# A change to a kernel

A Trainium2 kernel in Tile for eight cores. Each change is traced through the code before it is run; then its result is given, and at the end why.

## The inputs

From the reference program:

~~~python
kernel_name = 'mk_macaron_d1_jaxref_r4_e671de'
_drawn_inputs = setup_float32
def setup_float32(seed: int=0):
    np.random.seed(seed)
    _w = jnp.asarray
    def _L0_attn_setup():
        import jax, jax.numpy as jnp
        import numpy as np
        EMB, HEADS = (256, 16)
        S = EMB // HEADS
        key = jax.random.key(0)
        ks = jax.random.split(key, 7)
        b, t = (2, 512)
        sc = 0.02
        return {'x': jax.random.normal(ks[0], (b, t, EMB), jnp.float32), 'W_down': jax.random.normal(ks[1], (EMB, EMB), jnp.float32) * sc, 'tokeys': jax.random.normal(ks[2], (HEADS, S, S), jnp.float32) * sc, 'toqueries': jax.random.normal(ks[3], (HEADS, S, S), jnp.float32) * sc, 'tovalues': jax.random.normal(ks[4], (HEADS, S, S), jnp.float32) * sc, 'W_unify': jax.random.normal(ks[5], (EMB, EMB), jnp.float32) * sc, 'b_unify': jax.random.normal(ks[6], (EMB,), jnp.float32) * sc}
    _L0_attn_in = _L0_attn_setup()
    def _L0_ffn_setup():
        import jax, jax.numpy as jnp
        import numpy as np
        E = 8
        C = 320
        D = 256
        H = 1024
        B, S = (4, 512)
        key = jax.random.key(0)
        ks = jax.random.split(key, 12)
        sc = 0.02
        return {'input': jax.random.normal(ks[0], (B, S, D), jnp.float32), 'router_w': jax.random.normal(ks[1], (D, E), jnp.float32) * sc, 'router_b': jnp.zeros((E,), jnp.float32), 'w1': jax.random.normal(ks[2], (E, D, H), jnp.float32) * sc, 'b1': jnp.zeros((E, H), jnp.float32), 'w2': jax.random.normal(ks[3], (E, H, D), jnp.float32) * sc, 'b2': jnp.zeros((E, D), jnp.float32), 'ow1': jax.random.normal(ks[4], (D, H), jnp.float32) * sc, 'ob1': jnp.zeros((H,), jnp.float32), 'ow2': jax.random.normal(ks[5], (H, D), jnp.float32) * sc, 'ob2': jnp.zeros((D,), jnp.float32)}
    _L0_ffn_in = _L0_ffn_setup()
    _d = {'L0_attn_x': _L0_attn_in['x'], 'L0_attn_W_down': _L0_attn_in['W_down'], 'L0_attn_tokeys': _L0_attn_in['tokeys'], 'L0_attn_toqueries': _L0_attn_in['toqueries'], 'L0_attn_tovalues': _L0_attn_in['tovalues'], 'L0_attn_W_unify': _L0_attn_in['W_unify'], 'L0_attn_b_unify': _L0_attn_in['b_unify'], 'L0_ffn_router_w': _L0_ffn_in['router_w'], 'L0_ffn_router_b': _L0_ffn_in['router_b'], 'L0_ffn_w1': _L0_ffn_in['w1'], 'L0_ffn_b1': _L0_ffn_in['b1'], 'L0_ffn_w2': _L0_ffn_in['w2'], 'L0_ffn_b2': _L0_ffn_in['b2'], 'L0_ffn_ow1': _L0_ffn_in['ow1'], 'L0_ffn_ob1': _L0_ffn_in['ob1'], 'L0_ffn_ow2': _L0_ffn_in['ow2'], 'L0_ffn_ob2': _L0_ffn_in['ob2']}
    _x0 = _d['L0_attn_x']
    _d['L0_attn_x'] = jax.random.normal(jax.random.fold_in(jax.random.key(0), 1), (8, 1024, 256), dtype=_x0.dtype)
    del _x0
    return _d
def setup_float32(seed=0):
    import zlib
    import numpy as np
    out = dict(_drawn_inputs(seed))
    spreads = {'L0_ffn_router_b': (0.0, 0.1),
     'L0_ffn_b1': (0.0, 0.285),
     'L0_ffn_b2': (0.0, 0.1),
     'L0_ffn_ob1': (0.0, 0.1),
     'L0_ffn_ob2': (0.0, 0.1)}
    factors = {'L0_attn_W_down': 8.0,
     'L0_attn_tokeys': 8.0,
     'L0_attn_toqueries': 8.0,
     'L0_attn_tovalues': 8.0,
     'L0_attn_W_unify': 8.0,
     'L0_attn_b_unify': 7.205}
    for name, (base, spread) in spreads.items():
        noise = np.random.default_rng([zlib.crc32(name.encode()), seed]).standard_normal(out[name].shape)
        drawn = base * np.exp(spread * noise) if base else spread * noise
        out[name] = jnp.asarray(drawn.astype(out[name].dtype))
    for name, factor in factors.items():
        out[name] = (out[name] * factor).astype(out[name].dtype)
    return out
def setup_inputs():
    return {k: jnp.asarray(v).astype(jnp.bfloat16) for k, v in setup_float32(0).items()}
~~~

## The kernel

This version passes the check below. Parts that the changes do not touch are left out, as marked.

~~~python
import contextlib
from concourse import mybir
import concourse.bass as bass
from concourse.masks import make_identity, make_upper_triangular
from concourse.kernels.custom_comms.mesh import (
    tile_mesh_allgather_device,
    tile_mesh_alltoall_device,
    tile_mesh_reducescatter_device,
)
F32 = mybir.dt.float32
BF = mybir.dt.bfloat16
U32 = mybir.dt.uint32
I32 = mybir.dt.int32
AF = mybir.ActivationFunctionType
ALU = mybir.AluOpType
AX = mybir.AxisListType
ET = mybir.EngineType
GROUPS = [list(range(8))]
CAP = 320
YS = 384
PIECES = ((0, 3), (192, 2))
BIG = 100000.0
CORES = ("core_a", "core_b", "hbm")
ORDER = [7, 0, 1, 2, 3, 4, 5, 6]
EARLY1, LATE1 = [0, 1, 2, 3, 4, 5, 6], [7]
ROUNDS2, LATE2 = [[0, 1, 2, 3, 4]], [5, 6, 7]
FORCE_LATE = -1
FORCE_BAD = -1
def input_shard_spec():
    return {
        "L0_attn_x": (None, CORES, None),
        "L0_attn_W_down": (None, CORES),
        "L0_attn_tokeys": (CORES, None, None),
        "L0_attn_toqueries": (CORES, None, None),
        "L0_attn_tovalues": (CORES, None, None),
    }
def kernel(tc, ins, outs):
# ... lines 38 to 40 left out
    V, G, A, T, SY = nc.vector, nc.gpsimd, nc.scalar, nc.tensor, nc.sync
    es = contextlib.ExitStack()
    with es:
        sb = es.enter_context(tc.sbuf_pool(name="sb", bufs=1))
        wk = es.enter_context(tc.sbuf_pool(name="wk", bufs=2))
        pp = es.enter_context(tc.sbuf_pool(name="pp", bufs=3))
        dr = es.enter_context(tc.tile_pool(name="dr", bufs=1, space=bass.MemoryType.DRAM))
        psS = es.enter_context(tc.psum_pool(name="psS", bufs=2))
        psO = es.enter_context(tc.psum_pool(name="psO", bufs=1))
        psB = es.enter_context(tc.psum_pool(name="psB", bufs=3))
        es.enter_context(tc.manual_schedule())
        xt = sb.tile([128, 8, 256], BF, name="xt")
        for b0 in (6, 0, 2, 4):
            SY.dma_start(out=xt[:, b0 : b0 + 2, :], in_=x[b0 : b0 + 2, :, :].rearrange("b p f -> p b f"))
        rw = sb.tile([128, 2, 8], BF, name="rw")
        A.dma_start(out=rw[:], in_=ins["L0_ffn_router_w"][:, :].rearrange("(k p) e -> p k e", p=128))
        rb = sb.tile([128, 8], BF, name="rb")
        A.dma_start(out=rb[:], in_=ins["L0_ffn_router_b"][:].partition_broadcast(128))
        bT = sb.tile([72, 128], BF, name="bT")
        A.dma_start(out=bT[0:8, :], in_=ins["L0_ffn_ob1"][:].rearrange("(m p) -> m p", p=128))
        A.dma_start(out=bT[8:72, :], in_=ins["L0_ffn_b1"][:, :].rearrange("e (m p) -> (e m) p", p=128))
        ow1 = sb.tile([128, 2, 1024], BF, name="ow1")
        SY.dma_start(out=ow1[:], in_=ins["L0_ffn_ow1"][:, :].rearrange("(k p) h -> p k h", p=128))
        wd = sb.tile([128, 2, 32], BF, name="wd")
        A.dma_start(out=wd[:], in_=ins["L0_attn_W_down"][:, :].rearrange("(k p) c -> p k c", p=128))
        tqk = sb.tile([16, 3, 2, 16], BF, name="tqk")
        for t, nm in enumerate(("L0_attn_toqueries", "L0_attn_tokeys", "L0_attn_tovalues")):
            A.dma_start(out=tqk[:, t, :, :], in_=ins[nm][:, :, :].rearrange("h i k -> i h k"))
        ob2 = sb.tile([128, 256], BF, name="ob2")
        ow2 = sb.tile([128, 8, 256], BF, name="ow2")
        SY.dma_start(out=ow2[:], in_=ins["L0_ffn_ow2"][:, :].rearrange("(m p) f -> p m f", p=128))
        SY.dma_start(out=ob2[:], in_=ins["L0_ffn_ob2"][:].partition_broadcast(128))
        zero = sb.tile([128, 1280], BF, name="zero")
        G.memset(zero[:], 0.0)
        def make_contrib(tag, q=None):
            c = dr.tile([8 * CAP, 256], BF, name="contrib" + tag)
            cv = c[:].rearrange("(g a p) f -> g p a f", p=128, a=5)
            for g in range(4):
                (q or SY).dma_start(out=cv[g], in_=zero[:].rearrange("p (a f) -> p a f", f=256))
            return c
        contrib1 = make_contrib("1")
        bu = sb.tile([128, 256], BF, name="bu")
        SY.dma_start(out=bu[:], in_=ins["L0_attn_b_unify"][:].partition_broadcast(128))
        pid_s = SY.partition_id()
        w1 = sb.tile([128, 2, 1024], BF, name="w1")
        SY.dma_start(out=w1[:], in_=ins["L0_ffn_w1"][bass.ds(pid_s, 1), :, :].rearrange("o (k p) h -> p (o k) h", p=128))
        w2 = sb.tile([128, 8, 256], BF, name="w2")
        SY.dma_start(out=w2[:], in_=ins["L0_ffn_w2"][bass.ds(pid_s, 1), :, :].rearrange("o (m p) f -> p (o m) f", p=128))
        b2 = sb.tile([128, 256], BF, name="b2")
        SY.dma_start(out=b2[:], in_=ins["L0_ffn_b2"][bass.ds(pid_s, 1), :].rearrange("o f -> (o f)").partition_broadcast(128))
        wu = sb.tile([128, 2, 256], BF, name="wu")
        for r in range(8):
            SY.dma_start(out=wu[16 * r : 16 * r + 16, :, :], in_=ins["L0_attn_W_unify"][32 * r : 32 * r + 32, :].rearrange("(h i) f -> i h f", h=2))
        mhalf = sb.tile([128, 8], F32, name="mhalf")
        V.memset(mhalf[:], -0.5)
        warm = sb.tile([128, 8], F32, name="warm")
        A.activation(warm[:], mhalf[:], AF.Exp)
        idf = sb.tile([128, 128], F32, name="idf")
        make_identity(nc, idf[:])
        idb = sb.tile([128, 128], BF, name="idb")
        V.tensor_copy(idb[:], idf[:])
        trf = sb.tile([128, 128], F32, name="trf")
        make_upper_triangular(nc, trf[:], val=1.0, diag=True)
        trb = sb.tile([128, 128], BF, name="trb")
        V.tensor_copy(trb[:], trf[:])
        onesb = sb.tile([128, 1], BF, name="onesb")
        V.memset(onesb[:], 1.0)
        onesf = sb.tile([128, 128], F32, name="onesf")
        V.memset(onesf[:], 1.0)
        m1 = sb.tile([64, 8, 8], F32, name="m1")
        G.memset(m1[:], 1.0)
        G.affine_select(out=m1[:], in_=m1[:], pattern=[[-8, 8], [0, 8]], base=0, channel_multiplier=1, compare_op=ALU.is_ge, fill=0.0)
        G.affine_select(out=m1[:], in_=m1[:], pattern=[[8, 8], [1, 8]], base=0, channel_multiplier=-1, compare_op=ALU.is_gt, fill=0.0)
        pid = V.partition_id()
        v16 = sb.tile([64, 16], F32, name="v16")
        V.memset(v16[:, 0:8], 1.0)
        V.memset(v16[:, 8:16], 0.0)
        lt = sb.tile([64, 8], F32, name="lt")
        V.tensor_copy(lt[:], v16[:, bass.ds(8 - pid, 8)])
        wtie = sb.tile([128, 8, 8], F32, name="wtie")
        eoffc = sb.tile([128, 8, 8], F32, name="eoffc")
        eoffy = sb.tile([128, 8, 8], F32, name="eoffy")
# ... lines 123 to 126 left out
        bigt = sb.tile([128, 8, 8], F32, name="bigt")
        G.memset(bigt[:], BIG)
        lm = {}
        for tag, first in (("1", LATE1[0]), ("2", LATE2[0])):
            lm[tag] = sb.tile([64, 8], F32, name="lm" + tag)
            V.tensor_reduce(out=lm[tag][:, 0:1], in_=idf[0:64, 0:64].rearrange("p (e b) -> p e b", e=8)[:, :, first:8], axis=AX.XY, op=ALU.add)
        oh1 = sb.tile([128, 8, 8], BF, name="oh1")
        oh2 = sb.tile([128, 8, 8], BF, name="oh2")
        G.memset(oh2[:], 0.0)
        gmx = sb.tile([128, 8, 2, 1], F32, name="gmx")
        gmn = sb.tile([128, 8, 2, 1], F32, name="gmn")
        G.memset(gmx[:], 1.0)
        G.memset(gmn[:], 1.0)
        vas = []
        for i in range(2):
            va = sb.tile([128, 8, 2, 32], BF, name="va%d" % i)
            G.memset(va[:], 1.0)
            vas.append(va)
        bias = sb.tile([128, 72], F32, name="bias")
        bown = sb.tile([128, 8], F32, name="bown")
        ob2h = sb.tile([128, 256], F32, name="ob2h")
        b2h = sb.tile([128, 256], F32, name="b2h")
        xn = sb.tile([128, 8, 256], BF, name="xn")
        xnT = sb.tile([128, 2, 8, 128], BF, name="xnT")
        z1 = sb.tile([128, 8, 256], BF, name="z1")
        x1 = sb.tile([128, 8, 256], F32, name="x1")
        x1u = sb.tile([128, 8, 256], F32, name="x1u")
        x2 = sb.tile([128, 8, 256], F32, name="x2")
        xn2 = sb.tile([128, 8, 256], BF, name="xn2")
        xn2T = sb.tile([128, 2, 8, 128], BF, name="xn2T")
        z2 = sb.tile([128, 8, 256], BF, name="z2")
        wq = sb.tile([128, 2, 2, 64], BF, name="wq")
        wkk = sb.tile([128, 2, 2, 64], BF, name="wkk")
        wv = sb.tile([128, 2, 2, 16], BF, name="wv")
        tasks = []
        now = [0]
        phase = ["head"]
        done = set()
        def spawn(prio, gen, delay=0):
            tasks.append([prio, gen, now[0] + delay])
        def start(prio, gen):
            _, delay = next(gen)
            spawn(prio, gen, delay)
        def run(s, credit):
            now[0] = s
            tasks.sort(key=lambda t: t[0])
            n = 0
            while n < len(tasks):
                t = tasks[n]
                while credit > 0 and t[2] <= s:
                    try:
                        cost, delay = next(t[1])
# ... lines 179 to 183 left out
                n += 1
            tasks[:] = [t for t in tasks if t[1] is not None]
            return credit
        def until(cond):
            while not cond():
                yield 0, 1
        held_banks = [0]
        def grab(most=2):
            yield from until(lambda: held_banks[0] < most)
            held_banks[0] += 1
        def drop():
            held_banks[0] -= 1
        def drain(gen):
            for _ in gen:
                pass
        def ln_stats(tiles, src):
            n = len(tiles)
            st = wk.tile([128, n, 6], F32, name="st%d" % n, bufs=4)
            mv = wk.tile([128, n, 2], F32, name="mv%d" % n, bufs=4)
            for j, b in enumerate(tiles):
                V.bn_stats(st[:, j, :], src(b))
                V.bn_aggr(mv[:, j, :], st[:, j, :])
            rs = wk.tile([128, n], F32, name="rs%d" % n, bufs=4)
            G.tensor_scalar(rs[:], mv[:, :, 1], 1e-5, None, op0=ALU.add)
            G.tensor_tensor(out=rs[:], in0=rs[:], in1=mhalf[:, 0:n], op=ALU.pow)
            return lambda j, b, dst: V.tensor_scalar(dst, src(b), mv[:, j, 0:1], rs[:, j : j + 1], op0=ALU.subtract, op1=ALU.mult)
        def front():
            pairs = ([6, 7], [0, 1], [2, 3], [4, 5])
            mvs, rss, nms, pts = [], [], [], []
            def stats(n):
                st = wk.tile([128, 2, 6], F32, name="st2", bufs=4)
                mv = wk.tile([128, 2, 2], F32, name="mv2", bufs=4)
                for j, b in enumerate(pairs[n]):
                    V.bn_stats(st[:, j, :], xt[:, b, :])
                for j, b in enumerate(pairs[n]):
                    V.bn_aggr(mv[:, j, :], st[:, j, :])
                rs = wk.tile([128, 2], F32, name="rs2", bufs=4)
                G.tensor_scalar(rs[:], mv[:, :, 1], 1e-5, None, op0=ALU.add)
                G.tensor_tensor(out=rs[:], in0=rs[:], in1=mhalf[:, 0:2], op=ALU.pow)
                mvs.append(mv)
                rss.append(rs)
            def norms(n):
                mv, rs, (b0, b1) = mvs[n], rss[n], pairs[n]
                nm = wk.tile([128, 1], F32, name="nm2", bufs=4)
                V.scalar_tensor_tensor(out=nm[:], in0=mv[:, 0, 0:1], scalar=-1.0, in1=rs[:, 0:1], op0=ALU.mult, op1=ALU.mult)
                A.activation(xn[:, b0, :], xt[:, b0, :], AF.Identity, bias=nm[:], scale=rs[:, 0:1])
                V.tensor_scalar(xn[:, b1, :], xt[:, b1, :], mv[:, 1, 0:1], rs[:, 1:2], op0=ALU.subtract, op1=ALU.mult)
            def flip(n):
                b0 = pairs[n][0]
                p = psB.tile([128, 2, 2, 128], BF, name="ptx", tag="m")
                for j, b in enumerate(pairs[n]):
                    for k in range(2):
                        T.transpose(p[:, k, j, :], xn[:, b, k * 128 : (k + 1) * 128], idb[:])
                V.tensor_copy(xnT[:, :, b0 : b0 + 2, :], p[:])
                done.update(("xn", b) for b in pairs[n])
# ... lines 239 to 251 left out
        def route(tiles, xnT, oh):
            n = len(tiles)
            pl = psB.tile([128, 8, 8], F32, name="pl", tag="m")
# ... lines 255 to 257 left out
            lg = wk.tile([128, n, 8], F32, name="lg%d" % n)
            V.tensor_tensor(out=lg[:], in0=pl[:, 0:n, :], in1=rb[:].unsqueeze(1).to_broadcast([128, n, 8]), op=ALU.add)
            mx = wk.tile([128, n], F32, name="mx%d" % n)
# ... lines 261 to 267 left out
        def positions(tag, oh, late, lmask, res, with_bad=False, idx=True, after_idc=None):
            mine = wk.tile([64, 2], F32, name="mine")
            pc = psB.tile([64, 2], F32, name="pc", tag="m")
            T.matmul(pc[:, 0:1], oh[:].rearrange("p e b -> p (e b)"), onesb[:], start=True, stop=True)
            if with_bad:
                bd = wk.tile([128, 8, 2, 1], F32, name="bd")
                V.tensor_scalar(bd[:], gmn[:], 1e-25, None, op0=ALU.is_lt)
                V.scalar_tensor_tensor(out=bd[:], in0=gmx[:], scalar=1e30, in1=bd[:], op0=ALU.is_gt, op1=ALU.add)
                bs = wk.tile([128, 1], F32, name="bs")
# ... lines 277 to 282 left out
            every = wk.tile([64, 8, 2], F32, name="every")
# ... lines 284 to 291 left out
            j1 = wk.tile([64, 8], F32, name="j1")
            V.tensor_tensor(out=j1[:], in0=ev, in1=lt[:], op=ALU.mult)
            part = wk.tile([64, 1], F32, name="part")
            V.tensor_reduce(out=part[:], in_=j1[:], axis=AX.X, op=ALU.add)
            tot = wk.tile([64, 1], F32, name="tot")
            V.tensor_reduce(out=tot[:], in_=ev, axis=AX.X, op=ALU.add)
            rhs = wk.tile([64, 64], F32, name="rhs")
            V.tensor_scalar(rhs[:], idf[0:64, 0:64], part[:], None, op0=ALU.mult)
            V.scalar_tensor_tensor(out=rhs[:], in0=m1[:].rearrange("p e b -> p (e b)"), scalar=tot[:], in1=rhs[:], op0=ALU.mult, op1=ALU.add)
            yield from until(lambda: held_banks[0] < 2)
            pr = psB.tile([128, 8, 8], F32, name="pr", tag="m")
            prf = pr[:].rearrange("p e b -> p (e b)")
            T.matmul(prf, trb[:], oh[:].rearrange("p e b -> p (e b)"), start=True, stop=False)
            if late:
                pg = psB.tile([64, 16], F32, name="pg", tag="m")
                pf = pg
                T.matmul(pf[:, 0:1], m1[:].rearrange("p e b -> p (e b)"), tot[:], start=True, stop=True)
            T.matmul(prf, onesf[0:64, :], rhs[:], start=False, stop=True)
            if late:
                nl = len(late)
                fr = wk.tile([64, 2], F32, name="fr")
                V.tensor_reduce(out=fr[:, 1:2], in_=every[:, :, 1], axis=AX.X, op=ALU.add)
                V.scalar_tensor_tensor(out=fr[:, 0:1], in0=tot[:], scalar=0.5, in1=lmask, op0=ALU.is_gt, op1=ALU.mult)
                V.scalar_tensor_tensor(out=fr[:, 0:1], in0=pf[:, 0:1], scalar=float(CAP) - 0.5, in1=fr[:, 0:1], op0=ALU.is_lt, op1=ALU.mult)
                T.matmul(pg[0:1, 8:10], onesf[0:64, 0:1], fr[:], start=True, stop=True)
                mk = sb.tile([128, 8, nl], F32, name="mk" + tag)
                V.scalar_tensor_tensor(out=mk[:], in0=pr[:, :, late[0] : late[0] + nl], scalar=float(CAP) + 0.5,
                                       in1=oh[:, :, late[0] : late[0] + nl], op0=ALU.is_le, op1=ALU.mult)
            if idx:
                u = wk.tile([128, 8, 8], F32, name="u")
                V.scalar_tensor_tensor(out=u[:], in0=pr[:], scalar=float(CAP) + 0.5, in1=bigt[:], op0=ALU.is_gt, op1=ALU.mult)
                V.tensor_tensor(out=u[:], in0=u[:], in1=pr[:], op=ALU.add)
                w = wk.tile([128, 8, 8], F32, name="w")
                V.tensor_scalar(w[:], pr[:], 192.5, 64.0, op0=ALU.is_gt, op1=ALU.mult)
                d = wk.tile([128, 8, 8], F32, name="d")
                def index(nm, eo):
                    ix = sb.tile([128, 8], U32, name=nm + tag)
                    V.tensor_tensor(out=d[:], in0=u[:], in1=eo[:], op=ALU.add)
                    V.tensor_tensor(out=d[:], in0=d[:], in1=oh[:], op=ALU.mult)
                    df = wk.tile([128, 8], F32, name="df")
                    V.tensor_reduce(out=df[:], in_=d[:].rearrange("p e b -> p b e"), axis=AX.X, op=ALU.add)
                    V.tensor_copy(ix[:], df[:])
                    res[nm] = ix
                index("idc", eoffc)
                if after_idc:
                    after_idc()
            if late:
                fl = sb.tile([1, 16], I32, name="fl" + tag)
# ... lines 340 to 342 left out
            if idx:
                V.tensor_tensor(out=u[:], in0=u[:], in1=w[:], op=ALU.add)
                index("idy", eoffy)
            done.add(("pos", tag))
            yield 320, 0
        def act_free():
            return phase[0] != "attention"
        def relu(dst, src, bcol, act):
            if act:
                A.activation(dst, src, AF.Relu, bias=bcol)
            else:
                V.tensor_scalar(dst, src, bcol, 0.0, op0=ALU.add, op1=ALU.max)
        def overflow(tiles, xnT, z, mark=None):
            n, b0 = len(tiles), tiles[0]
            hT = wk.tile([128, 8, n * 128], BF, name="hTo%d" % n, bufs=3 if n == 1 else 1)
            per = 4 if n == 1 else 1
            for m0 in range(0, 8, per):
                yield from grab()
                ph = psB.tile([128, per, n * 128], F32, name="pho", tag="m")
                for mi in range(per):
                    m = m0 + mi
                    for k in range(2):
                        T.matmul(ph[:, mi, :], ow1[:, k, m * 128 : (m + 1) * 128], xnT[:, k, b0 : b0 + n, :].rearrange("p b t -> p (b t)"), start=(k == 0), stop=(k == 1))
                    if per > 1 and mi == 1:
                        yield 512, 0
                for mi in range(per):
                    m = m0 + mi
                    relu(hT[:, m, :], ph[:, mi, :], bias[:, m : m + 1], act_free() and (m % 2 == 0 or phase[0] == "head"))
                drop()
                yield (512 if n == 1 else 256 * n), 0
            if n == 1:
                yield 0, 1
            for j, b in enumerate(tiles):
                yield from grab()
                py = psB.tile([128, 256], F32, name="pyo", tag="m")
                for m in range(8):
                    T.matmul(py[:], hT[:, m, j * 128 : (j + 1) * 128], ow2[:, m, :], start=(m == 0), stop=(m == 7))
                    if m % 2 and m < 7:
                        yield 512, 0
                V.scalar_tensor_tensor(out=z[:, b, :], in0=py[:], scalar=0.5, in1=ob2h[:], op0=ALU.mult, op1=ALU.add)
                drop()
                if mark:
                    done.add((mark, b))
                yield 512, 0
        def dispatch(tag, tiles, contrib, res, xn, z, zmark, after):
            prev = []
            for n, b in enumerate(tiles):
                si = G.indirect_dma_start(
                    out=contrib[:], out_offset=bass.IndirectOffsetOnAxis(ap=res["idc"][:, b : b + 1], axis=0),
                    in_=xn[:, b, :], in_offset=None, bounds_check=8 * CAP - 1, oob_is_err=False)
                for q in prev:
                    tc.declare_no_dep(si.ins, q, reason="the ranks of distinct tokens are distinct rows")
                prev.append(si.ins)
                if n == 3:
                    yield 0, 1
                    yield from until(lambda: "ln0" in done)
            yield from until(lambda: "ag0" in done)
            if tag == "1":
                V.tensor_scalar(b2h[:], b2[:], 0.5, None, op0=ALU.mult)
            cv = contrib[:].rearrange("(s q) f -> s q f", s=8)
            yall = dr.tile([8 * YS, 256], BF, name="yall" + tag)
            yv = yall[:].rearrange("(r q) f -> r q f", r=8)
            def scatter_sum(n):
                q0, na = PIECES[n]
                buf = wk.tile([64, na, 256], BF, name="buf%d" % n, bufs=1)
                tile_mesh_reducescatter_device(
                    tc, buf[:], cv[:, q0 : q0 + 64 * na, :], "R S (p a) f -> S p a f", sizes={"a": na, "p": 64}, replica_groups=GROUPS, op=ALU.add)
                return buf
            bufs = [scatter_sum(0)]
            yield 0, 5
            bufs.append(scatter_sum(1))
            y = wk.tile([128, 3, 256], BF, name="y", bufs=1)
            for n, (q0, na) in enumerate(PIECES):
                nq = 64 * na
                buf = bufs[n]
                pt = psB.tile([128, 2, na, 64], BF, name="pt%d" % n, tag="m")
                bufT = wk.tile([128, 2, nq], BF, name="bufT%d" % n, bufs=1)
# ... lines 420 to 425 left out
                hT = wk.tile([128, 8, nq], BF, name="hTe%d" % n, bufs=1)
                per = 512 // nq
                for m0 in range(0, 8, per):
                    ph = psB.tile([128, per, nq], F32, name="phe", tag="m")
                    for mi in range(per):
                        m = m0 + mi
                        for k in range(2):
                            T.matmul(ph[:, mi, :], w1[:, k, m * 128 : (m + 1) * 128], bufT[:, k, :], start=(k == 0), stop=(k == 1))
                    for mi in range(per):
                        m = m0 + mi
                        relu(hT[:, m, :], ph[:, mi, :], bown[:, m : m + 1], act_free() and m % 2 == 0)
                    yield 2 * per * nq, 0
                yield 0, (1 if not act_free() else 0)
                for t in range(-(-nq // 128)):
                    sz = min(128, nq - 128 * t)
                    tt = 2 * n + t
                    yield from grab()
                    py = psB.tile([128, 256], F32, name="pye", tag="m")
                    for m in range(8):
                        T.matmul(py[0:sz, :], hT[:, m, t * 128 : t * 128 + sz], w2[:, m, :], start=(m == 0), stop=(m == 7))
                        if m == 3:
                            yield 1024, 0
                    V.scalar_tensor_tensor(out=y[0:sz, tt, :], in0=py[0:sz, :], scalar=0.5, in1=b2h[0:sz, :], op0=ALU.mult, op1=ALU.add)
                    drop()
                    yield 1024, 0
                if n == 0:
                    V.tensor_copy(y[64:128, 1, :], y[64:128, 0, :])
                    tile_mesh_allgather_device(tc, yv[:, 0:256, :], y[:, 0:2, :], "R q t f -> S R (t q) f", replica_groups=GROUPS, stream="d")
                else:
                    tile_mesh_allgather_device(tc, yv[:, 256:384, :], y[:, 2, :], "R q f -> S R q f", replica_groups=GROUPS, stream="d")
            yield 0, 4
            for b in tiles:
                yield from until(lambda: (zmark, b) in done)
                G.indirect_dma_start(
                    out=z[:, b, :], out_offset=None, in_=yall[:],
                    in_offset=bass.IndirectOffsetOnAxis(ap=res["idy"][:, b : b + 1], axis=0),
                    bounds_check=8 * YS - 1, oob_is_err=False)
                after(b)
                yield 0, (4 if tag == "1" else 0)
        def late_dense(late, xnT, z, mk, fl, engines):
            lc = wk.tile([128, 8], F32, name="lc", bufs=1)
            V.tensor_reduce(out=lc[:], in_=mk[:], axis=AX.X, op=ALU.add)
            pl = psB.tile([1, 8], F32, name="pgl", tag="m")
            T.matmul(pl[:], onesf[:, 0:1], lc[:], start=True, stop=True)
            V.tensor_copy(fl[:, 8:16], pl[:])
            for e in range(8):
                ve = nc.values_load(fl[0:1, 8 + e : 9 + e], engines=engines, min_val=0, max_val=128 * len(late))
                with tc.If(ve > 0):
                    lw1 = wk.tile([128, 2, 1024], BF, name="lw1", bufs=1)
                    SY.dma_start(out=lw1[:], in_=ins["L0_ffn_w1"][e, :, :].rearrange("(k p) h -> p k h", p=128))
                    lw2 = wk.tile([128, 8, 256], BF, name="lw2", bufs=1)
                    SY.dma_start(out=lw2[:], in_=ins["L0_ffn_w2"][e, :, :].rearrange("(m p) f -> p m f", p=128))
                    lb2 = wk.tile([128, 256], BF, name="lb2", bufs=1)
                    SY.dma_start(out=lb2[:], in_=ins["L0_ffn_b2"][e, :].partition_broadcast(128))
                    lbh = wk.tile([128, 256], F32, name="lbh", bufs=1)
                    V.tensor_scalar(lbh[:], lb2[:], 0.5, None, op0=ALU.mult)
                    n, b0 = len(late), late[0]
                    hT = wk.tile([128, 8, n * 128], BF, name="hTl%d" % n, bufs=1)
                    for m in range(8):
                        ph = psB.tile([128, n * 128], F32, name="phl", tag="m")
                        for k in range(2):
                            T.matmul(ph[:], lw1[:, k, m * 128 : (m + 1) * 128], xnT[:, k, b0 : b0 + n, :].rearrange("p b t -> p (b t)"), start=(k == 0), stop=(k == 1))
                        relu(hT[:, m, :], ph[:], bias[:, 8 + 8 * e + m : 9 + 8 * e + m], False)
                    for j, b in enumerate(late):
                        py = psB.tile([128, 256], F32, name="pyl", tag="m")
                        for m in range(8):
                            T.matmul(py[:], hT[:, m, j * 128 : (j + 1) * 128], lw2[:, m, :], start=(m == 0), stop=(m == 7))
                        dl = wk.tile([128, 256], F32, name="dl", bufs=1)
                        V.scalar_tensor_tensor(out=dl[:], in0=py[:], scalar=0.5, in1=lbh[:], op0=ALU.mult, op1=ALU.add)
                        V.tensor_tensor(out=dl[:], in0=dl[:], in1=z[:, b, :], op=ALU.subtract)
                        V.scalar_tensor_tensor(out=z[:, b, :], in0=dl[:], scalar=mk[:, e, j : j + 1], in1=z[:, b, :], op0=ALU.mult, op1=ALU.add)
        def biases():
            pb = psB.tile([128, 72], BF, name="pb", tag="m")
            T.transpose(pb[:], bT[:], idb[0:72, 0:72])
            V.tensor_copy(bias[:], pb[:])
            V.tensor_copy(bown[:], bias[:, bass.ds(pid * 8 + 8, 8)])
        def attn_weights():
            tT = wk.tile([16, 3, 2, 16], BF, name="tT", bufs=1)
            pT = psB.tile([16, 3, 2, 16], BF, name="pT", tag="m")
# ... lines 505 to 508 left out
            wdT = wk.tile([16, 2, 2, 128], BF, name="wdT", bufs=1)
            pw = psB.tile([16, 2, 2, 128], BF, name="pw", tag="m")
            for k in range(2):
                for h in range(2):
                    T.transpose(pw[:, k, h, :], wd[:, k, h * 16 : (h + 1) * 16], idb[:])
            V.tensor_copy(wdT[:], pw[:])
            V.memset(wq[:], 0.0)
            V.memset(wkk[:], 0.0)
            yield 512, 1
            pz = psB.tile([128, 2, 3, 2, 16], F32, name="pz", tag="m")
            for k in range(2):
                for t in range(3):
                    for h in range(2):
                        T.matmul(pz[:, k, t, h, :], wdT[:, k, h, :], tT[:, t, h, :], start=True, stop=True)
            V.tensor_copy(wq[:, :, :, 0:16], pz[:, :, 0, :, :])
            V.tensor_copy(wkk[:, :, :, 0:16], pz[:, :, 1, :, :])
            V.tensor_copy(wv[:], pz[:, :, 2, :, :])
            yield 512, 0
        qkvs = {}
        def qkv(i, first=True):
            b = ORDER[i]
            if first:
                yield from until(lambda: ("z1", b) in done)
                V.tensor_tensor(out=x1[:, b, :], in0=z1[:, b, :], in1=xt[:, b, :], op=ALU.add)
            xa = wk.tile([128, 256], BF, name="xa")
            norm = ln_stats([b], lambda b: x1[:, b, :])
            done.add("ln%d" % i)
            yield 0, (1 if phase[0] == "head" else 2)
            norm(0, b, xa[:])
            if phase[0] != "head":
                yield 0, 1
            p = psB.tile([128, 2, 128], BF, name="pa", tag="m")
            for k in range(2):
                T.transpose(p[:, k, :], xa[:, k * 128 : (k + 1) * 128], idb[:])
            xm = wk.tile([128, 256], BF, name="xm")
            V.tensor_copy(xm[:], p[:].rearrange("p k t -> p (k t)"))
            xall = wk.tile([128, 8, 256], BF, name="xall")
            tile_mesh_allgather_device(tc, xall[:], xm[:], "R p f -> S p R f", replica_groups=GROUPS, stream="x")
            G.tensor_tensor(out=x1u[:, b, :], in0=x1[:, b, :], in1=bu[:], op=ALU.add)
            done.add("ag%d" % i)
            yield 256, (2 if phase[0] == "head" else 6)
            qT = wk.tile([128, 1024], BF, name="qT")
            kT = wk.tile([128, 1024], BF, name="kT")
            va = vas[i % 2]
            xq = xall[:].rearrange("p r (k j q t) -> p k q r j t", k=2, j=2, q=2)
            for dst, w in ((kT, wkk), (qT, wq)):
                for h in range(2):
                    yield from grab()
                    pq = psB.tile([128, 512], F32, name="pq", tag="m")
                    for k in range(2):
                        mv = xall[:, 4 * h : 4 * h + 4, k * 128 : (k + 1) * 128] if w is wkk else xq[:, k, h, :, :, :]
                        T.matmul(pq[:], w[:, k, :, :].rearrange("p h i -> p (h i)"), mv, start=(k == 0), stop=(k == 1))
                        if k == 0:
                            yield 512, 0
                    V.tensor_copy(dst[:, h * 512 : (h + 1) * 512], pq[:])
                    drop()
                    yield 512, 0
            pv = psB.tile([128, 256], F32, name="pv", tag="m")
            for c in range(4):
                for k in range(2):
                    T.matmul(pv[32 * c : 32 * c + 32, :], wv[:, k, :, :].rearrange("p h i -> p (h i)"),
                             xall[:, :, k * 128 + 32 * c : k * 128 + 32 * c + 32], start=(k == 0), stop=(k == 1), skip_group_check=True)
            vt = wk.tile([128, 256], F32, name="vt")
            V.transpose(vt[:], pv[:])
            V.tensor_copy(va[:, :, :, 0:16], vt[:].rearrange("p (r h i) -> p r h i", r=8, h=2))
            qkvs[i] = (qT, kT, va)
            yield 640, 0
        def unify(b, oT):
            pu = psB.tile([128, 256], F32, name="pu", tag="m")
            for h in range(2):
                for j in range(2):
                    T.matmul(pu[64 * j : 64 * j + 64, :], oT[:, j, h, :, :].rearrange("p q t -> p (q t)"), wu[:, h, :],
                             start=(h == 0), stop=(h == 1), skip_group_check=True)
            V.tensor_tensor(out=x2[:, b, :], in0=pu[:], in1=x1u[:, b, :], op=ALU.add)
            norm = ln_stats([b], lambda b: x2[:, b, :])
            yield 512, 2
            norm(0, b, xn2[:, b, :])
            yield 0, 1
            p3 = psB.tile([128, 2, 128], BF, name="p3", tag="m")
            for k in range(2):
                T.transpose(p3[:, k, :], xn2[:, b, k * 128 : (k + 1) * 128], idb[:])
            V.tensor_copy(xn2T[:, :, b, :], p3[:])
            yield 256, 1
            route([b], xn2T, oh2)
            done.add(("oh2", b))
            yield 64, 0
        def finish(i, acc):
            b = ORDER[i]
            aT = wk.tile([128, 8, 2, 32], F32, name="aT")
            V.transpose(aT[:].rearrange("p r j i -> p (r j i)"), acc[:])
            rc = wk.tile([128, 8, 2, 1], F32, name="rc")
            V.reciprocal(rc[:], aT[:, :, :, 16:17])
            o = wk.tile([128, 8, 32], BF, name="o")
            V.tensor_tensor(out=o[:].rearrange("p r (j i) -> p r j i", j=2), in0=aT[:, :, :, 0:16],
                            in1=rc[:].to_broadcast([128, 8, 2, 16]), op=ALU.mult)
            og = wk.tile([128, 8, 32], BF, name="og")
            tile_mesh_alltoall_device(tc, og[:], o[:], replica_groups=GROUPS, stream="a")
            V.tensor_tensor(out=gmx[:], in0=gmx[:], in1=aT[:, :, :, 16:17], op=ALU.max)
            V.tensor_tensor(out=gmn[:], in0=gmn[:], in1=aT[:, :, :, 16:17], op=ALU.min)
            yield 0, (4 if act_free() else 5)
            ogp = wk.tile([128, 2, 8, 16], BF, name="ogp")
            V.tensor_copy(ogp[:].rearrange("p j r i -> p r j i"), og[:].rearrange("p r (j i) -> p r j i", j=2))
            yield 0, 1
            p2 = psB.tile([128, 2, 128], BF, name="p2", tag="m")
            for j in range(2):
                T.transpose(p2[:, j, :], ogp[:, j, :, :].rearrange("p r i -> p (r i)"), idb[:])
            oT = wk.tile([128, 2, 2, 2, 32], BF, name="oT")
            V.tensor_copy(oT[:].rearrange("p j h q t -> p j q h t"), p2[:].rearrange("p j (q h t) -> p j q h t", q=2, h=2))
            yield 256, 1
            yield from unify(b, oT)
            spawn(3, tile2(b), 0)
        def tile2(b):
            yield from overflow([b], xn2T, z2, "z2o")
            if b in LATE2:
                yield from emit([b])
        def emit(tiles):
            n = len(tiles)
            oo = wk.tile([128, n, 256], BF, name="oo%d" % n)
            for j, b in enumerate(tiles):
                V.tensor_tensor(out=oo[:, j, :], in0=z2[:, b, :], in1=x2[:, b, :], op=ALU.add)
            oall = wk.tile([128, 8, n, 256], BF, name="oall%d" % n)
            tile_mesh_allgather_device(tc, oall[:].rearrange("p r j f -> p r (j f)"), oo[:].rearrange("p j f -> p (j f)"), "R p f -> S p R f", replica_groups=GROUPS, stream="o")
            yield 0, 5
            for j, b in enumerate(tiles):
                SY.dma_start(out=out[b, :, :].rearrange("(r p) f -> p r f", p=128), in_=oall[:, :, j, :])
            yield 0, 0
        def ffn1():
            yield from until(lambda: all(("xn", b) in done for b in range(8)))
            route(list(range(8)), xnT, oh1)
            yield 64, 0
            res = {}
            V.tensor_scalar(ob2h[:], ob2[:], 0.5, None, op0=ALU.mult)
            yield from positions("1", oh1, LATE1, lm["1"][:, 0:1], res, after_idc=lambda: start(0.5, dispatch("1", EARLY1, contrib1, res, xn, z1, "z1o", lambda b: spawn(0, mark("z1", b), 2))))
            yield from until(lambda: all(("z1o", b) in done for b in LATE1))
            some(ov1, 1)
            eng = (ET.PE, ET.DVE, ET.SP)
            v = nc.values_load(res["fl"][0:1, 0:1], engines=eng, min_val=0, max_val=64)
            with tc.If(v > FORCE_LATE if FORCE_LATE >= 0 else v > 0):
                late_dense(LATE1, xnT, z1, res["mk"], res["fl"], eng)
            done.update(("z1", b) for b in LATE1)
        def held(gen):
            yield from until(lambda: "ag0" in done)
            yield from gen
        def mark(what, b):
            done.add((what, b))
            yield 0, 0
        def over1():
            yield from overflow([0, 1, 2, 3], xnT, z1, "z1o")
            yield from until(lambda: "ag1" in done)
            for b in (4, 5, 6):
                yield from overflow([b], xnT, z1, "z1o")
        ov1 = over1()
        def some(gen, n):
            for _ in range(n):
                next(gen)
        def ffn2():
            for n, rnd in enumerate(ROUNDS2):
                contrib = make_contrib("2%d" % n, A)
                yield from until(lambda: all(("oh2", b) in done for b in rnd))
                res = {}
                yield from positions("2%d" % n, oh2, None, None, res)
                got = []
                def after(b, rnd=rnd, got=got):
                    got.append(b)
                    if len(got) == 2 or b == rnd[-1]:
                        spawn(2, emit(got[:]), 2)
                        got.clear()
                start(0.5, dispatch("2%d" % n, rnd, contrib, res, xn2, z2, "z2o", after))
        def qk(c):
            i, r, qc = c // 16, c % 16 // 2, c % 2
            qT, kT, _ = qkvs[i]
            S = psS.tile([128, 2, 512], F32, name="S")
            for h in range(2):
                T.matmul(S[:, h, :], kT[64 * h : 64 * h + 64, r * 128 : (r + 1) * 128], qT[64 * h : 64 * h + 64, qc * 512 : (qc + 1) * 512], start=True, stop=True)
            return S
        accs = {}
        def pv(g, P):
            i, r = g // 8, g % 8
            if r == 0:
                accs[i] = psO.tile([128, 512], F32, name="acc")
            for qc in range(2):
                for h in range(2):
                    p = 32 * (h + 2 * qc)
                    T.matmul(accs[i][p : p + 32, :], qkvs[i][2][:, r, h, :], P[:, qc, h, :], start=(r == 0), stop=(r == 7), skip_group_check=True)
            if r == 7:
                gen = finish(i, accs.pop(i))
                _, delay = next(gen)
                spawn(0, gen, delay)
# ... lines 697 to 709 left out
        S = {0: qk(0)}
# ... lines 711 to 714 left out
        for c in range(128):
# ... lines 716 to 743 left out
            if c % 2 == 0:
                P = pp.tile([128, 2, 2, 512], BF, name="P")
# ... lines 746 to 771 left out
~~~

## The check

Each version is built for the chip and then run in the instruction-level simulator with its race detector on. The run must end, and the outputs must be finite and agree with the reference within bounds. A version can fail by a data race, a semaphore race, a deadlock, NaN or inf, wrong values, a read of memory that it has not written, or a refusal by the build. The simulator fills memory that was never written with NaN and refuses most reads of bytes that still belong to an earlier tile. Tile gives a tile its slot at its first write; tiles of one tag take their slots in the order in which the code first writes them, while other ready work may be reordered; a deadlock over slots is found when the kernel is built.

## Change 1, to the kernel above

~~~diff
--- before.py
+++ after.py
@@ -23,6 +23,7 @@
 CORES = ("core_a", "core_b", "hbm")
 ORDER = [7, 0, 1, 2, 3, 4, 5, 6]
 EARLY1, LATE1 = [0, 1, 2, 3, 4, 5, 6], [7]
+GROUPS2 = [[7], [0, 1], [2, 3], [4, 5], [6]]
 ROUNDS2, LATE2 = [[0, 1, 2, 3, 4]], [5, 6, 7]
 FORCE_LATE = -1
 FORCE_BAD = -1
@@ -142,6 +143,12 @@
             va = sb.tile([128, 8, 2, 32], BF, name="va%d" % i)
             G.memset(va[:], 1.0)
             vas.append(va)
+        qTs, kTs = [], []
+        for i in range(2):
+            for nm, lst in (("qT", qTs), ("kT", kTs)):
+                t = sb.tile([128, 1024], BF, name="%s%d" % (nm, i))
+                G.memset(t[:], 0.0)
+                lst.append(t)
         bias = sb.tile([128, 72], F32, name="bias")
         bown = sb.tile([128, 8], F32, name="bown")
         ob2h = sb.tile([128, 256], F32, name="ob2h")
@@ -149,14 +156,13 @@
         xn = sb.tile([128, 8, 256], BF, name="xn")
         xnT = sb.tile([128, 2, 8, 128], BF, name="xnT")
         z1 = sb.tile([128, 8, 256], BF, name="z1")
-        x1 = sb.tile([128, 8, 256], F32, name="x1")
         x1u = sb.tile([128, 8, 256], F32, name="x1u")
         x2 = sb.tile([128, 8, 256], F32, name="x2")
         xn2 = sb.tile([128, 8, 256], BF, name="xn2")
         xn2T = sb.tile([128, 2, 8, 128], BF, name="xn2T")
         z2 = sb.tile([128, 8, 256], BF, name="z2")
-        wq = sb.tile([128, 2, 2, 64], BF, name="wq")
-        wkk = sb.tile([128, 2, 2, 64], BF, name="wkk")
+        wq = sb.tile([128, 2, 2, 16], BF, name="wq")
+        wkk = sb.tile([128, 2, 2, 16], BF, name="wkk")
         wv = sb.tile([128, 2, 2, 16], BF, name="wv")
         tasks = []
         now = [0]
@@ -354,8 +360,8 @@
                 V.tensor_scalar(dst, src, bcol, 0.0, op0=ALU.add, op1=ALU.max)
         def overflow(tiles, xnT, z, mark=None):
             n, b0 = len(tiles), tiles[0]
-            hT = wk.tile([128, 8, n * 128], BF, name="hTo%d" % n, bufs=3 if n == 1 else 1)
-            per = 4 if n == 1 else 1
+            hT = wk.tile([128, 8, n * 128], BF, name="hTo%d" % n, bufs={1: 3, 2: 2}.get(n, 1))
+            per = {1: 4, 2: 2}.get(n, 1)
             for m0 in range(0, 8, per):
                 yield from grab()
                 ph = psB.tile([128, per, n * 128], F32, name="pho", tag="m")
@@ -363,13 +369,13 @@
                     m = m0 + mi
                     for k in range(2):
                         T.matmul(ph[:, mi, :], ow1[:, k, m * 128 : (m + 1) * 128], xnT[:, k, b0 : b0 + n, :].rearrange("p b t -> p (b t)"), start=(k == 0), stop=(k == 1))
-                    if per > 1 and mi == 1:
+                    if per == 4 and mi == 1 or per == 2 and mi == 0:
                         yield 512, 0
                 for mi in range(per):
                     m = m0 + mi
                     relu(hT[:, m, :], ph[:, mi, :], bias[:, m : m + 1], act_free() and (m % 2 == 0 or phase[0] == "head"))
                 drop()
-                yield (512 if n == 1 else 256 * n), 0
+                yield (512 if n <= 2 else 256 * n), 0
             if n == 1:
                 yield 0, 1
             for j, b in enumerate(tiles):
@@ -480,7 +486,7 @@
                     lbh = wk.tile([128, 256], F32, name="lbh", bufs=1)
                     V.tensor_scalar(lbh[:], lb2[:], 0.5, None, op0=ALU.mult)
                     n, b0 = len(late), late[0]
-                    hT = wk.tile([128, 8, n * 128], BF, name="hTl%d" % n, bufs=1)
+                    hT = wk.tile([128, 8, n * 128], BF, name="hTl%d" % n, tag="hTl", bufs=1)
                     for m in range(8):
                         ph = psB.tile([128, n * 128], F32, name="phl", tag="m")
                         for k in range(2):
@@ -512,16 +518,14 @@
                 for h in range(2):
                     T.transpose(pw[:, k, h, :], wd[:, k, h * 16 : (h + 1) * 16], idb[:])
             V.tensor_copy(wdT[:], pw[:])
-            V.memset(wq[:], 0.0)
-            V.memset(wkk[:], 0.0)
             yield 512, 1
             pz = psB.tile([128, 2, 3, 2, 16], F32, name="pz", tag="m")
             for k in range(2):
                 for t in range(3):
                     for h in range(2):
                         T.matmul(pz[:, k, t, h, :], wdT[:, k, h, :], tT[:, t, h, :], start=True, stop=True)
-            V.tensor_copy(wq[:, :, :, 0:16], pz[:, :, 0, :, :])
-            V.tensor_copy(wkk[:, :, :, 0:16], pz[:, :, 1, :, :])
+            V.tensor_copy(wq[:], pz[:, :, 0, :, :])
+            V.tensor_copy(wkk[:], pz[:, :, 1, :, :])
             V.tensor_copy(wv[:], pz[:, :, 2, :, :])
             yield 512, 0
         qkvs = {}
@@ -529,9 +533,10 @@
             b = ORDER[i]
             if first:
                 yield from until(lambda: ("z1", b) in done)
-                V.tensor_tensor(out=x1[:, b, :], in0=z1[:, b, :], in1=xt[:, b, :], op=ALU.add)
+                x1 = wk.tile([128, 256], F32, name="x1")
+                V.tensor_tensor(out=x1[:], in0=z1[:, b, :], in1=xt[:, b, :], op=ALU.add)
             xa = wk.tile([128, 256], BF, name="xa")
-            norm = ln_stats([b], lambda b: x1[:, b, :])
+            norm = ln_stats([b], lambda b: x1[:])
             done.add("ln%d" % i)
             yield 0, (1 if phase[0] == "head" else 2)
             norm(0, b, xa[:])
@@ -544,25 +549,31 @@
             V.tensor_copy(xm[:], p[:].rearrange("p k t -> p (k t)"))
             xall = wk.tile([128, 8, 256], BF, name="xall")
             tile_mesh_allgather_device(tc, xall[:], xm[:], "R p f -> S p R f", replica_groups=GROUPS, stream="x")
-            G.tensor_tensor(out=x1u[:, b, :], in0=x1[:, b, :], in1=bu[:], op=ALU.add)
+            G.tensor_tensor(out=x1u[:, b, :], in0=x1[:], in1=bu[:], op=ALU.add)
             done.add("ag%d" % i)
             yield 256, (2 if phase[0] == "head" else 6)
-            qT = wk.tile([128, 1024], BF, name="qT")
-            kT = wk.tile([128, 1024], BF, name="kT")
+            qT, kT = qTs[i % 2], kTs[i % 2]
             va = vas[i % 2]
-            xq = xall[:].rearrange("p r (k j q t) -> p k q r j t", k=2, j=2, q=2)
-            for dst, w in ((kT, wkk), (qT, wq)):
+            yield from grab()
+            pk = psB.tile([128, 2, 256], F32, name="pk", tag="m")
+            for t, w in ((0, wkk), (1, wq)):
+                for c in range(4):
+                    for k in range(2):
+                        T.matmul(pk[32 * c : 32 * c + 32, t, :], w[:, k, :, :].rearrange("p h i -> p (h i)"),
+                                 xall[:, 2 * c : 2 * c + 2, k * 128 : (k + 1) * 128], start=(k == 0), stop=(k == 1), skip_group_check=True)
+                if t == 0:
+                    yield 512, 0
+            kq = wk.tile([128, 2, 256], BF, name="kq")
+            V.tensor_copy(kq[:, 0, :], pk[:, 0, :])
+            V.tensor_copy(kq[:, 1, :].rearrange("p (q j t) -> p j q t", q=2, j=4), pk[:, 1, :].rearrange("p (j q t) -> p j q t", q=2, j=4))
+            drop()
+            for c in range(4):
                 for h in range(2):
-                    yield from grab()
-                    pq = psB.tile([128, 512], F32, name="pq", tag="m")
-                    for k in range(2):
-                        mv = xall[:, 4 * h : 4 * h + 4, k * 128 : (k + 1) * 128] if w is wkk else xq[:, k, h, :, :, :]
-                        T.matmul(pq[:], w[:, k, :, :].rearrange("p h i -> p (h i)"), mv, start=(k == 0), stop=(k == 1))
-                        if k == 0:
-                            yield 512, 0
-                    V.tensor_copy(dst[:, h * 512 : (h + 1) * 512], pq[:])
-                    drop()
-                    yield 512, 0
+                    src = slice(32 * c + 16 * h, 32 * c + 16 * h + 16)
+                    SY.dma_start(out=kT[64 * h : 64 * h + 16, c * 256 : (c + 1) * 256], in_=kq[src, 0, :])
+                    SY.dma_start(out=qT[64 * h : 64 * h + 16, :].rearrange("p (q c n) -> p q c n", q=2, c=4)[:, :, c, :],
+                                 in_=kq[src, 1, :].rearrange("p (q n) -> p q n", q=2))
+            yield 512, 0
             pv = psB.tile([128, 256], F32, name="pv", tag="m")
             for c in range(4):
                 for k in range(2):
@@ -616,11 +627,14 @@
             V.tensor_copy(oT[:].rearrange("p j h q t -> p j q h t"), p2[:].rearrange("p j (q h t) -> p j q h t", q=2, h=2))
             yield 256, 1
             yield from unify(b, oT)
-            spawn(3, tile2(b), 0)
-        def tile2(b):
-            yield from overflow([b], xn2T, z2, "z2o")
-            if b in LATE2:
-                yield from emit([b])
+            for grp in GROUPS2:
+                if b in grp and all(("oh2", t) in done for t in grp):
+                    spawn(3, tile2(grp), 0)
+        def tile2(tiles):
+            yield from overflow(tiles, xn2T, z2, "z2o")
+            late = [b for b in tiles if b in LATE2]
+            if late:
+                yield from emit(late)
         def emit(tiles):
             n = len(tiles)
             oo = wk.tile([128, n, 256], BF, name="oo%d" % n)
~~~

### Trace

1. Hunks in order.
- `GROUPS2` is a new constant that lists which tiles share one overflow pass.
- Four persistent tiles qT0, kT0, qT1, kT1 ([128,1024] BF, 2048 B each) are zeroed by `G.memset`.
- The `x1` sb tile (8192 B) goes, and `wq`/`wkk` shrink from 64 to 16 columns per half.
- `overflow`: for n=2, hTo2 has two buffers and per=2; one yield condition changes.
- `late_dense`: hTl gets the shared tag "hTl".
- `attn_weights`: two memsets go, and the copies fill all of `wq`/`wkk`.
- `qkv`: `x1` is a wk tile of 1024 B with two slots. K and Q are projected in four column tiles into one bank `pk`, copied to `kq`, and moved by 16 SP DMAs.
- `finish`/`tile2`: overflow is spawned per group and late tiles are emitted per group.

2. Are rows 16..63 and 80..127 of kT and qT defined? `qk` reads `kT[64 * h : 64 * h + 64, ...]`, which is 64 rows. Formerly the zero columns of `wkk` and `wq` filled them. Now the DMAs write only rows 0..15 and 64..79, and `G.memset(t[:], 0.0)` covers all 128 rows of each of the four tiles before any DMA. Nothing else printed writes the other rows, so they stay zero for every i.

3. Weights. `V.tensor_copy(wq[:], pz[:, :, 0, :, :])` has shape [128,2,2,16] on both sides, so every byte is written and the lost memset leaves no hole. `w[:, k, :, :]` flattens to 32 contiguous columns, giving M=32.

4. PSUM of `pk`: 2 x 256 x 4 = 2048 B, one bank. Trip t=0, c=0: k=0 start and k=1 stop into partitions 0..31, columns 0..255; moving is `xall[:, 0:2, 0:128]`, then `128:256`, 256 columns each. Middle trip t=0, c=2: partitions 64..95, ranks 4 and 5. Last trip t=1, c=3: partitions 96..127, columns 256..511, ranks 6 and 7.
Does the start of t=1 spoil t=0? The Trainium skill (PSUM page) says a first matmul clears only bits, over bank x quadrants written, and keeps data. Each t=0 group of a quadrant was closed at k=1, so no partial sum is open. All matmuls use the full 128 rows and differ only in column tile, so the row-tile hazard does not arise.

5. Can DVE read `pk[:, 0, :]` while PE writes t=1? All 16 matmuls are issued before the first `V.tensor_copy(kq[:, 0, :], ...)`. Tile serializes two engines' accesses to the same bank within a tensor, so the copy waits for the t=1 matmuls. The bank is held by `grab()` over the yield and dropped after the copies, so at most two are held out of three slots.

6. K layout. Old column: h*512 + (r mod 4)*128 + t = r*128 + t. New: partition 32c+16h+i, column (r mod 2)*128 + t, sent to row 64h+i, column c*256 + (r mod 2)*128 + t, with r = 2c + r mod 2. For r=5 (c=2): 512+128 = 640 = 5*128. Last: c=3, r=7 gives 768+128 = 896. Equal.

7. Q layout. Old: `"p r (k j q t) -> p k q r j t"` puts token j*64+q*32+t of rank r at q*512 + r*64 + j*32 + t. New: PSUM column r2*128 + j*64 + q*32 + t is read as J*64+q*32+t with J = 2*r2+j, in order j q t. The destination `"p (q j t) -> p j q t"` puts it at q*128 + J*32 + t. The DMA sends (q, n) to q*512 + c*128 + n. For r=5, j=1, q=1, t=0: c=2, J=3, kq column 128+96 = 224; n=96; qT column 512+256+96 = 864. Old: 512+320+32 = 864. Equal. The iteration shapes are [128,4,2,32] on both sides of the copy and [16,2,128] on both sides of the DMA.

8. DMA legality. SBUF to SBUF, same dtype, issued on SP, with partitions in dim 0 of both patterns (16 rows). Runs of 512 B and 256 B are small, a speed matter only. The DMAs wait for the DVE copies, and `kq` (two slots) is released only when its DMAs are done.

9. Reuse of qT/kT across i. qkv(2) writes the tiles that qk(0) read. Tile orders the DMA behind earlier-traced matmuls only; if qkv(i+2) were traced before the last qk of i, the reads would get new data. Which step starts a qkv is in left-out lines of the main loop. The evidence that prints: `va = vas[i % 2]` already lives by the same rule and is read by `pv`, in the same attention pass. The new code removes 3072 units of credit before the va write (4096 down to 1024), so va is overwritten sooner. Still, `yield 256, (2 if head else 6)` and the earlier delays of 2 and 1 come first. No printed line shows the order broken; a residue stays open.

10. Is `x1` bound before its reads? It is assigned under `if first:`; with first=False the name would be unbound. No printed call passes False, and no printed line outside `qkv` uses `x1`. front and the main loop are partly left out, so this cannot be settled further. Its readers are bn_stats, `norm` and the G add to `x1u`, all within one qkv; with two slots, only three passes open at once would stall. The tile `xa` already has two slots over a part of that span.

11. overflow with n=2: m0 = 0, 2, 4, 6. `ph` is [128,2,256] F32, 2048 B; mi=0 closes, yield 512, mi=1 starts and stops. The relu reads follow both. `xnT[:, k, 0:2, :]` flattens contiguously to 256. Then j=0 reads `hT[:, m, 0:128]` and j=1 `128:256`. For n=4, per=1 and bufs=1 as before; for n=1 the `mi == 1` yield remains.

12. Groups. ORDER finishes 7, 0, 1, ..., 6. [7] spawns at 7, [0,1] at 1, [4,5] at 5, [6] at 6. b=0 finds ("oh2",1) missing and spawns nothing. A double spawn needs b=1 to reach oh2 before b=0 resumes from one `yield 64, 0`, though they start 16 steps apart. Dispatch waits on `until(lambda: (zmark, b) in done)`, and marks for 4 now come after 5; tile 5 does not depend on dispatch, so no cycle. emit([5]), [6], [7] cover LATE2 once each, and 0..4 go through `after`.

13. Space. Removed: x1 8192, qT/kT in wk 8192, weights 768. Added: 8192 persistent, x1 2048, kq 2048, hTo2 2 x 4096 = 8192. Net +3328 B, less whatever the shared hTl tag saves. A rough sum of the printed tiles lands near 200 KiB of about 208 KiB, but the left-out tiles and the collectives' own buffers prevent a total. This is the main build risk, unproved.

14. hTl tag: one slot sized to the largest; uses lie in successive If bodies, so a later one waits for the earlier.

15. Weighing. No fault follows from printed lines. The riskiest new access is the qk read of DMA-assembled qT/kT; the full-tile memset and the matching index arithmetic of steps 6 and 7 close its contents, and Tile's tracking closes the order to the DMAs. Left open are the SBUF total, unseen uses of `x1`, and the unseen start of qkv. The forecast is a pass.

Verdict before the run: it passes the check (chance of passing: 78 in 100).

### Result

The version passed the check.

## Why change 1 passed

A near version deadlocked:

~~~text
concourse.bass_interp.DeadlockException: Deadlock detected!
Tile hTl1_561 (needed by I-534, BassTileConditionalBlock from kernel.py::660) is waiting for a slot of tag 'hTbig' of pool 'wk' (bufs=1); all of that tag's slots are held by hTo4_454.
If the tiles on a line above must be live at the same time, raise bufs= for their tag or give some of them another tag.
Core 0, ins I-1077, InstTensorTensor from kernel.py::537 deadlocked waiting for instruction I-941, InstTensorScalarPtr from kernel.py::502 to complete in instruction I-1077
[cut]
~~~

From that version to this one:

~~~diff
--- before.py
+++ after.py
@@ -361,5 +361,5 @@
         def overflow(tiles, xnT, z, mark=None):
             n, b0 = len(tiles), tiles[0]
-            hT = wk.tile([128, 8, n * 128], BF, name="hTo%d" % n, tag="hTo%d" % n if n < 3 else "hTbig", bufs={1: 3, 2: 2}.get(n, 1))
+            hT = wk.tile([128, 8, n * 128], BF, name="hTo%d" % n, bufs={1: 3, 2: 2}.get(n, 1))
             per = {1: 4, 2: 2}.get(n, 1)
             for m0 in range(0, 8, per):
@@ -487,5 +487,5 @@
                     V.tensor_scalar(lbh[:], lb2[:], 0.5, None, op0=ALU.mult)
                     n, b0 = len(late), late[0]
-                    hT = wk.tile([128, 8, n * 128], BF, name="hTl%d" % n, tag="hTbig", bufs=1)
+                    hT = wk.tile([128, 8, n * 128], BF, name="hTl%d" % n, tag="hTl", bufs=1)
                     for m in range(8):
                         ph = psB.tile([128, n * 128], F32, name="phl", tag="m")
~~~

The place where the near version broke was the slot tag of `hTl1`, because a four-tile buffer is live across the If that writes it. `ffn1` calls `some(ov1, 1)` just before `with tc.If(...)`. A `next` on `over1` there runs inside `overflow([0, 1, 2, 3], ...)`: with n=4, `per` is 1, so two matmuls and one `relu` into one `hT[:, m, :]` come before its yield. `hTo4` therefore takes its slot before the If. Its last readers, the `pyo` matmuls of tiles 0 to 3, are written only after it.

In this version `hTo4` keeps its default tag and `late_dense` uses `tag="hTl"`, so the If body needs nothing that `hTo4` holds. The near version put both under "hTbig" with bufs=1. Its message says `hTl1_561`, needed by the conditional block, waits for a slot held by `hTo4_454`. That slot is freed only after work that lies behind the block.

The wait of I-1077 on I-941 is likely a consequence: the `x1` add of `qkv` reads `z1`, which the If writes. The message does not say which tiles those are.

The deciding rule, shown by the message, is that tiles of one tag share its `bufs` slots. The kernel before change 1 kept the two apart by the default names `hTo4` and `hTl1`; the version that passed does so by `hTo4` and the tag "hTl".

On a chip. No chip run of this version is shown, and a pass in the simulator leaves that open.

The trace in hindsight. The forecast was right. Steps 6 and 7 decided the new data path; their columns recount to 640, 224 and 864, and step 13's net recounts to 3328 B. Step 14 looked only at `hTl` against itself and never asked whether `hTo4` is live across the If, which is the risk the near run exposes.

The result settles that the space fits, that `x1` is never unbound, and that this run met no race or wrong value from the qkv order of step 9. Steps 9, 10 and 13 leaned on left-out lines; step 12's 16-step spacing did too. The double spawn it dismisses was not isolated by any run.

To carry over. When a change merges slot tags, list every tile of the tag that is already written when a conditional block begins and still has readers after it. Under `tc.manual_schedule()`, with bufs=1, such a tile and one first written inside the block cannot share the tag when one of those later readers is on an engine of the block, as the `pyo` matmuls on PE are here.
